# A change to a kernel

A Trainium2 kernel in raw Bass for eight cores. Each change is traced through the code before it is run; then its result is given, and at the end why.

## The inputs

From the reference program:

~~~python
kernel_name = 'mk_prb_d1_jaxref_1024_1404c6'
def setup_inputs(seed: int = 0):
    np.random.seed(seed)
    _w = jnp.asarray
    def _L0_attn_setup():
        import jax, jax.numpy as jnp
        import numpy as np
        D_MODEL = 1024
        N_HEADS = 16
        D_LATENT = 256
        HEAD_DIM = D_MODEL // N_HEADS
        def apply_rope(x):
            B, T, H, D = x.shape
            inv_freq = 1.0 / 10000.0 ** (jnp.arange(0, D, 2, dtype=jnp.float32) / D)
            t = jnp.arange(T, dtype=jnp.float32)
            freqs = t[:, None] * inv_freq[None, :]
            sin_f = jnp.sin(freqs)[None, :, None, :]
            cos_f = jnp.cos(freqs)[None, :, None, :]
            x1, x2 = jnp.split(x, 2, axis=-1)
            return jnp.concatenate([x1 * cos_f - x2 * sin_f, x1 * sin_f + x2 * cos_f], axis=-1)
        key = jax.random.key(seed)
        ks = jax.random.split(key, 10)
        B, T = (4, 4096)
        s = lambda fan_in: 1.0 / np.sqrt(fan_in)
        return {'x': jax.random.normal(ks[0], (B, T, D_MODEL), dtype=jnp.float32), 'Wq': jax.random.normal(ks[1], (D_MODEL, D_MODEL), dtype=jnp.float32) * s(D_MODEL), 'bq': jnp.zeros((D_MODEL,), jnp.float32), 'Wdown': jax.random.normal(ks[2], (D_MODEL, D_LATENT), dtype=jnp.float32) * s(D_MODEL), 'bdown': jnp.zeros((D_LATENT,), jnp.float32), 'Wup': jax.random.normal(ks[3], (D_LATENT, 2 * D_MODEL), dtype=jnp.float32) * s(D_LATENT), 'bup': jnp.zeros((2 * D_MODEL,), jnp.float32), 'Wout': jax.random.normal(ks[4], (D_MODEL, D_MODEL), dtype=jnp.float32) * s(D_MODEL), 'bout': jnp.zeros((D_MODEL,), jnp.float32)}
    _L0_attn_in = _L0_attn_setup()
    def _L0_ffn_setup():
        import jax, jax.numpy as jnp
        import numpy as np
        B, S, D, E = (2, 2048, 1024, 8)
        key = jax.random.key(seed)
        ks = jax.random.split(key, 5)
        x = jax.random.normal(ks[0], (B, S, D), dtype=jnp.float32)
        router_w = jax.random.normal(ks[1], (E, D), dtype=jnp.float32) * 0.02
        router_b = jnp.zeros((E,), dtype=jnp.float32)
        expert_w = jax.random.normal(ks[2], (E, D, D), dtype=jnp.float32) * 0.02
        expert_b = jnp.zeros((E, D), dtype=jnp.float32)
        return {'x': x, 'router_w': router_w, 'router_b': router_b, 'expert_w': expert_w, 'expert_b': expert_b}
    _L0_ffn_in = _L0_ffn_setup()
    _d = {
        "L0_attn_x": _L0_attn_in["x"],
        "L0_attn_Wq": _L0_attn_in["Wq"],
        "L0_attn_bq": _L0_attn_in["bq"],
        "L0_attn_Wdown": _L0_attn_in["Wdown"],
        "L0_attn_bdown": _L0_attn_in["bdown"],
        "L0_attn_Wup": _L0_attn_in["Wup"],
        "L0_attn_bup": _L0_attn_in["bup"],
        "L0_attn_Wout": _L0_attn_in["Wout"],
        "L0_attn_bout": _L0_attn_in["bout"],
        "L0_ffn_router_w": _L0_ffn_in["router_w"],
        "L0_ffn_router_b": _L0_ffn_in["router_b"],
        "L0_ffn_expert_w": _L0_ffn_in["expert_w"],
        "L0_ffn_expert_b": _L0_ffn_in["expert_b"],
    }
    _x0 = _d["L0_attn_x"]
    _d["L0_attn_x"] = jax.random.normal(jax.random.fold_in(jax.random.key(seed), 1), (8, 4096, 1024), dtype=_x0.dtype)
    del _x0
    return _d
~~~

## The kernel

This version passes the check below. Parts that the changes do not touch are left out, as marked.

~~~python
import numpy as np
import concourse.bass as bass
import concourse.mybir as mybir
from concourse.bass_utils import run_bass_kernel_spmd
F32 = mybir.dt.float32
BF16 = mybir.dt.bfloat16
I32 = mybir.dt.int32
AF = mybir.ActivationFunctionType
ALU = mybir.AluOpType
AX = mybir.AxisListType
NCORES = 8
T_ALL = 4096
TOK = 256
NT = T_ALL // TOK
NTILE = 39
EROWS = 4096
TABROWS = 8 * EROWS + 128
def build_core():
    nc = bass.Bass("TRN2", target_bir_lowering=False)
    def din(name, shape, dt=F32):
        return nc.dram_tensor(name, shape, dt, kind="ExternalInput").ap()
    x_d = din("x", [T_ALL, 1024])
    xT_d = din("xT", [NT, 128, 2048])
    wq_d = din("wq", [4, 128, 2048])
    wdn_d = din("wdn", [128, 2048])
    wk_d = din("wk", [128, 2048])
    wv_d = din("wv", [128, 2048])
    wo_d = din("wo", [2, 128, 4096])
    exw_d = din("exw", [16, 128, 4096])
    rwT_d = din("rwT", [128, 256])
    bq_d = din("bq", [128, 8])
    bk_d = din("bk", [128, 8])
    bv_d = din("bv", [128, 8])
    bdn_d = din("bdn", [128, 2])
    exb_d = din("exb", [8, 1024])
    bo_d = din("bo", [1, 1024])
    rb_d = din("rb", [128, 8])
    out_d = nc.dram_tensor("out", [T_ALL + 256, 1024], F32, kind="ExternalOutput").ap()
    xs_d = nc.dram_tensor("xs", [T_ALL + 1, 1024], BF16).ap()
    tab_d = nc.dram_tensor("tab", [TABROWS, 2], I32).ap()
    EXP0 = 16512
    cur = [EXP0 + 8 * 16384]
    def at(name, shape, dt, offset):
        return nc.alloc_sbuf_tensor_at(name, shape, dt, offset=offset)
    def new(name, shape, dt):
        n = 1
        for s in shape[1:]:
            n *= s
        n *= 2 if dt == BF16 else 4
        o = cur[0]
        cur[0] += (n + 31) // 32 * 32
        assert cur[0] <= 229368, cur[0]
        return at(name, shape, dt, o)
    def hi(c):
        return EXP0 + 8192 * c + 4096
    wx = [at("wx%d" % c, [128, 4096], BF16, EXP0 + 8192 * c) for c in range(16)]
    x0b = [at("x0b%d" % g, [128, 1024], F32, hi(g)) for g in range(2)]
    xT = [at("xT%d" % r, [128, 1024], F32, hi(2 + r)) for r in range(2)]
    wq = [at("wq%d" % b, [128, 2048], BF16, hi(4 + b)) for b in range(4)]
    wk = at("wk_sb", [128, 2048], BF16, hi(8))
    wv = at("wv_sb", [128, 2048], BF16, hi(9))
    wdn = at("wdn_sb", [128, 2048], BF16, hi(10))
    xnT = at("xnT", [128, 2048], BF16, hi(11))
    xn = at("xn", [128, 2048], BF16, hi(12))
    x1b = [at("x1b%d" % g, [128, 1024], F32, hi(13 + g)) for g in range(2)]
    M0 = hi(15)
# ... lines 67 to 76 left out
    tri8 = at("tri8", [128, 64], F32, M0 + 2976)
    wo = new("wo_sb", [128, 8192], BF16)
    x2b = [new("x2b%d" % g, [128, 1024], F32) for g in range(2)]
    x3b = [new("x3b%d" % g, [128, 1024], F32) for g in range(2)]
# ... lines 81 to 89 left out
    lat = new("lat", [128, 512], BF16)
    exb9 = new("exb9", [128, 1024], BF16)
    idbf = new("idbf", [128, 128], BF16)
    umat = new("umat", [128, 128], BF16)
# ... lines 94 to 133 left out
    par39 = new("par39", [128, NTILE], F32)
    idf = new("idf", [128, NTILE], F32)
    gate = new("gate", [128, NTILE], F32)
    idxg = new("idxg", [128, NTILE], I32)
    idxs = new("idxs", [128, NTILE], I32)
    fill = at("fill", [128, 512], I32, sf_off(nc, sf))
    OT0 = sf_off(nc, oT[0])
    irow = at("irow", [128, 128], F32, OT0)
    onesf = at("onesf", [128, 128], F32, OT0 + 512)
    c32 = at("c32", [128, 32], F32, OT0 + 1536)
    jm = at("jm", [128, 128], F32, OT0 + 1664)
    je = at("je", [128, 32], F32, OT0 + 2176)
    rsum = at("rsum", [128, 8], F32, OT0 + 2304)
    dif8 = at("dif8", [128, 64], F32, OT0 + 2560)
    pr8 = at("pr8", [128, 128], F32, OT0 + 2816)
    QS0 = sf_off(nc, qs)
    KS0 = sf_off(nc, ks)
    VS0 = sf_off(nc, vs)
    NG = 6
    xga = [at("xga%d" % b, [128, 1024], BF16, hi(11) + 2048 * b) for b in range(2)]
    xg = [at("xg%d" % b, [128, 1024], BF16, (QS0 if b < 3 else VS0) + 2048 * (b % 3))
          for b in range(NG)]
    xgT = [at("xgT%d" % b, [128, 1024], BF16, KS0 + 2048 * b) for b in range(2)]
    mrow = new("mrow", [64, 256], I32)
    midf = at("midf", [64, 128], F32, M0 + 1280)
    mgf = at("mgf", [64, 128], F32, M0 + 1792)
    X2O = sf_off(nc, x2b[0])
    yb = [at("y%d" % b, [128, 1024], F32, X2O + 4096 * b) for b in range(4)]
    meta_f = meta[:].bitcast(F32)
    mrow_f = mrow[:].bitcast(F32)
    from contextlib import ExitStack
    with ExitStack() as st:
        e = st.enter_context
        ps = e(nc.psum_tensor("ps", [128, 4096], F32))
        ps_bf = ps[:].bitcast(BF16)
        def sem(n):
            return e(nc.semaphore(n))
        g_const = sem("g_const")
        d_x = [sem("d_x%d" % b) for b in range(4)]
        d_o = [sem("d_o%d" % b) for b in range(4)]
        d_xt0 = sem("d_xt0")
        d_xt = sem("d_xt")
        d_xs = sem("d_xs")
        d_zero = sem("d_zero")
        d_xq = sem("d_xq")
        d_xk = sem("d_xk")
        d_xv = sem("d_xv")
        d_small = sem("d_small")
        d_rw = sem("d_rw")
        d_exb = sem("d_exb")
        d_wdn = sem("d_wdn")
        d_wq = [sem("d_wq%d" % b) for b in range(4)]
        d_wk = sem("d_wk")
        d_wv = sem("d_wv")
        d_wo = sem("d_wo")
        d_elo = sem("d_elo")
        d_ehi = sem("d_ehi")
        d_tab = sem("d_tab")
        d_scat = sem("d_scat")
        d_meta = sem("d_meta")
        d_ga = [sem("d_ga%d" % b) for b in range(2)]
        d_g = [sem("d_g%d" % b) for b in range(NG)]
        d_y = [sem("d_y%d" % b) for b in range(4)]
        p_rw = sem("p_rw")
        p_lat = sem("p_lat")
        p_gt = sem("p_gt")
        p_q = sem("p_q")
        p_av = sem("p_av")
        p_k = sem("p_k")
        p_v = sem("p_v")
        p_xt = sem("p_xt")
        p_rp = sem("p_rp")
        p_s = sem("p_s")
        p_vt = sem("p_vt")
        p_lg = sem("p_lg")
        p_rk = sem("p_rk")
        p_op = sem("p_op")
        p_meta = sem("p_meta")
        p_gx = sem("p_gx")
        p_y = sem("p_y")
        a_lat = sem("a_lat")
        a_rstd = sem("a_rstd")
        a_ava = sem("a_ava")
        a_avb = sem("a_avb")
        a_apply = sem("a_apply")
        a_v = sem("a_v")
        a_rp = sem("a_rp")
        a_exp = sem("a_exp")
        a_vst = sem("a_vst")
        a_gexp = sem("a_gexp")
# ... lines 224 to 240 left out
        v_idx = sem("v_idx")
        v_y = sem("v_y")
        block = e(nc.Block())
        def re(a, pat, **kw):
            return a.rearrange(pat, **kw)
        def bank(b, n=512):
            return ps[:, 512 * b:512 * b + n]
        LG0 = 7 * 512 + 256
# ... lines 249 to 251 left out
        def blocks(t):
            return re(t[:], "p (s c t) -> p s c t", s=7, c=8)
        @block.gpsimd
        def _(gpsimd):
            def iota(out, pat, base=0, cm=0):
                return gpsimd.iota(out, pat, base=base, channel_multiplier=cm,
                                   allow_small_or_imprecise_dtypes=True)
            def wload(dst, src, s):
                gpsimd.dma_start(out=dst, in_=src).then_inc(s, 16)
# ... lines 261 to 275 left out
            gpsimd.drain()
            gpsimd.iota(fl[:, :, 0], [[0, 2], [1, 128]], base=T_ALL,
                        channel_multiplier=0)
            gpsimd.drain().then_inc(g_const, 1)
# ... lines 280 to 285 left out
            for r in range(2):
                wload(wo[:, 4096 * r:4096 * r + 4096], wo_d[r], d_wo)
            gpsimd.wait_ge(v_const, 1)
            wload(exb9[0:8, :], exb_d, d_exb)
            wload(exb9[8:9, :], bo_d, d_exb)
            def elo(c):
                wload(wx[c][:, 0:2048], exw_d[c][:, 0:2048], d_elo)
            def ehi(c):
                wload(wx[c][:, 2048:4096], exw_d[c][:, 2048:4096], d_ehi)
            def scatter(i):
                gpsimd.wait_ge(v_slot, i + 1)
                for g in range(2):
                    c = 2 * i + g
                    gpsimd.indirect_dma_start(
                        out=tab_d[:, :],
                        out_offset=bass.IndirectOffsetOnAxis(ap=sloti[:, c:c + 1], axis=0),
                        in_=meta[:, 2 * c:2 * c + 2], in_offset=None).then_inc(d_scat, 16)
            def gather(j):
                dst = xga[j] if j < 2 else xg[(j - 2) % NG]
                s = d_ga[j] if j < 2 else d_g[(j - 2) % NG]
                gpsimd.indirect_dma_start(
                    out=dst[:], out_offset=None, in_=xs_d[:, :],
                    in_offset=bass.IndirectOffsetOnAxis(ap=idxg[:, j:j + 1], axis=0),
                ).then_inc(s, 16)
            gpsimd.wait_ge(d_tab, 32)
            for i in range(NT):
                scatter(i)
                if i >= 1:
                    gpsimd.wait_ge(d_xv, 32 * (i + 1))
                if 1 <= i <= 13:
                    elo(i - 1)
                if 11 <= i <= 13:
                    elo(i + 2)
                if i == NT - 2:
                    gpsimd.wait_ge(d_o[0], 32 * 4)
                    ehi(0)
                    ehi(1)
                    gpsimd.wait_ge(p_rp, NT)
                    ehi(2)
                    ehi(3)
                    gpsimd.wait_ge(d_xs, 16 * NT)
                    ehi(12)
            gpsimd.wait_ge(d_scat, 32 * NT)
            gpsimd.wait_ge(v_tab, 1)
            gpsimd.indirect_dma_start(
                out=mrow[0:NTILE, :], out_offset=None,
                in_=re(tab_d, "(t p) two -> t (p two)", p=128),
                in_offset=bass.IndirectOffsetOnAxis(ap=rowi[0:NTILE, 0:1], axis=0),
            ).then_inc(d_meta, 16)
            gpsimd.wait_ge(p_lat, NT)
            ehi(10)
            gpsimd.wait_ge(d_o[1], 32 * 4)
            ehi(13)
            ehi(14)
            gpsimd.wait_ge(d_zero, 16)
            gpsimd.wait_ge(v_idx, 1)
            gpsimd.wait_ge(p_q, 4 * NT)
            gather(0)
            gather(1)
            ehi(4)
            ehi(5)
            gpsimd.wait_ge(p_s, 2 * NT)
            for j in range(2, 5):
                gather(j)
            gpsimd.wait_ge(p_v, 2 * NT)
            for c in range(6, 10):
                ehi(c)
            gpsimd.wait_ge(p_vt, 2 * NT)
            for j in range(5, 8):
                gather(j)
            gpsimd.wait_ge(p_meta, 1)
            ehi(15)
            gpsimd.wait_ge(p_gx, 2)
            ehi(11)
            for j in range(NTILE):
                if j >= 2 and j + NG < NTILE:
                    gpsimd.wait_ge(p_gx, j + 1)
                    gather(j + NG)
                gpsimd.wait_ge(v_y, j + 1)
                if j == 0:
                    for b in range(2, 4):
                        gpsimd.wait_ge(d_o[b], 32 * 4)
                if j >= 2:
                    gpsimd.wait_ge(d_y[(j - 2) % 4], 16 * ((j - 2) // 4 + 1))
                gpsimd.indirect_dma_start(
                    out=out_d[:, :],
                    out_offset=bass.IndirectOffsetOnAxis(ap=idxs[:, j:j + 1], axis=0),
                    in_=yb[j % 4][:], in_offset=None,
                    compute_op=ALU.add).then_inc(d_y[j % 4], 16)
            for b in range(4):
                gpsimd.wait_ge(d_y[b], 16 * ((NTILE - 1 - b) // 4 + 1))
        @block.vector
        def _(vector):
            tt = vector.tensor_tensor
            vector.memset(onesb[:], 1.0)
            vector.memset(onesf[:], 1.0 / 1024.0)
            vector.memset(epsc[:], 1e-5)
            vector.memset(tabi[:], 0)
            vector.memset(exb9[:], 0.0)
            vector.memset(ghT[:], 0.0)
            for b in range(3):
                vector.memset(ghx[b][:], 0.0)
            vector.drain()
            for b in range(3):
                vector.memset(re(ghx[b][:], "p (g c) -> p g c", g=2)[:, :, 8:9], 1.0)
            vector.drain().then_inc(v_const, 1)
            vector.wait_ge(g_const, 1)
            vector.tensor_scalar(out=idbf[:], in0=irow[:], scalar1=icol[:, 0:1],
                                 scalar2=None, op0=ALU.is_equal)
            vector.tensor_scalar(out=utri[:], in0=irow[:], scalar1=icol[:, 0:1],
                                 scalar2=None, op0=ALU.is_gt)
            vector.tensor_scalar(out=c32[:], in0=c32[:], scalar1=icol[:, 0:1],
                                 scalar2=None, op0=ALU.is_equal)
            vector.tensor_scalar(out=umat[:], in0=jm[:], scalar1=icol[:, 0:1],
                                 scalar2=None, op0=ALU.is_equal)
            vector.tensor_scalar(out=emat[:], in0=je[:], scalar1=icol[:, 0:1],
                                 scalar2=-1.0e9, op0=ALU.is_equal, op1=ALU.mult)
            vector.tensor_scalar(out=tri8[:], in0=dif8[:], scalar1=0.0,
                                 scalar2=None, op0=ALU.is_ge)
            vector.tensor_copy(out=par39[:], in_=pr8[:, 0:NTILE])
            vector.tensor_scalar(out=id32[:], in0=irow[0:64, 0:64], scalar1=icol[0:64, 0:1],
                                 scalar2=None, op0=ALU.is_equal)
            vector.drain()
            vector.tensor_reduce(out=sel[:], in_=re(c32[:], "p (c e) -> p e c", c=4),
                                 axis=AX.X, op=ALU.add)
            vector.drain().then_inc(v_const, 1)
            def stats_half(i, g):
                if g == 0:
                    vector.wait_ge(d_x[i % 4], 32 * (i // 4 + 1))
                for s in range(2):
                    vector.bn_stats(out=stats[:, 12 * g + 6 * s:12 * g + 6 * s + 6],
                                    in_=xb[i % 4][g][:, 512 * s:512 * s + 512])
            def stats_aggr():
                vector.drain()
                for g in range(2):
                    vector.bn_aggr(out=mv[:, 2 * g:2 * g + 2],
                                   in_=stats[:, 12 * g:12 * g + 12])
                vector.drain().then_inc(v_stats, 1)
            def neg_mean(i):
                vector.wait_ge(a_rstd, i + 1)
                vector.scalar_tensor_tensor(
                    out=negb[:], in0=re(mv[:], "p (g two) -> p g two", two=2)[:, :, 0],
                    scalar=-1.0, in1=rinv[:], op0=ALU.mult,
                    op1=ALU.mult).then_inc(v_negb, 1)
            def xnt_evac(i):
                for g in range(2):
                    vector.wait_ge(p_xt, 2 * i + g + 1)
                    vector.tensor_copy(
                        out=re(xnT[:], "p (k t) -> p k t", k=8)[:, :, 128 * g:128 * g + 128],
                        in_=re(ps_bf[:, 1024 * g:1024 * (1 + g)],
                               "p (k t) -> p k t", k=8)).then_inc(v_xt, 1)
            def routing1(i):
                l3 = re(lg[:], "p (g e) -> p g e", g=2)
                v3 = re(val[:], "p (g e) -> p g e", g=2)
                vector.wait_ge(p_lg, i + 1)
                tt(out=l3, in0=re(ps[:, LG0:LG0 + 16], "p (g e) -> p g e", g=2),
                   in1=rinv[:].unsqueeze(2).broadcast_to([128, 2, 8]), op=ALU.mult)
                vector.drain()
                tt(out=l3, in0=l3, in1=rbt[:].unsqueeze(1).broadcast_to([128, 2, 8]),
                   op=ALU.add)
                vector.drain()
                vector.tensor_reduce(out=mxl[:], in_=l3, axis=AX.X, op=ALU.max)
                vector.drain()
                tt(out=l3, in0=l3, in1=mxl[:].unsqueeze(2).broadcast_to([128, 2, 8]),
                   op=ALU.subtract)
                vector.drain().then_inc(v_lg, 1)
                vector.scalar_tensor_tensor(out=val[:], in0=lg[:], scalar=0.0, in1=w8[:],
                                            op0=ALU.is_ge, op1=ALU.mult)
                vector.drain()
                vector.tensor_reduce(out=vm[:], in_=v3, axis=AX.X, op=ALU.max)
                vector.drain()
                tt(out=re(oh[:], "p (g e) -> p g e", g=2), in0=v3,
                   in1=vm[:].unsqueeze(2).broadcast_to([128, 2, 8]), op=ALU.is_equal)
                vector.drain().then_inc(v_oh, 1)
            def routing2(i):
                t3 = re(t1[:], "p (g e) -> p g e", g=2)
                o3 = re(oh[:], "p (g e) -> p g e", g=2)
                gate = re(meta_f, "p (c two) -> p c two", two=2)[:, 2 * i:2 * i + 2, 1]
                vector.wait_ge(p_rk, i + 1)
                tt(out=t3, in0=re(ps[:, RK0:RK0 + 16], "p (g e) -> p g e", g=2),
                   in1=base[:].unsqueeze(1).broadcast_to([128, 2, 8]), op=ALU.add)
                vector.wait_ge(a_gexp, i + 1)
                vector.tensor_reduce(out=den[:], in_=re(gex[:], "p (g e) -> p g e", g=2),
                                     axis=AX.X, op=ALU.add)
                vector.drain()
                tt(out=t3, in0=t3, in1=o3, op=ALU.mult)
                vector.reciprocal(out=gate, in_=den[:])
                tt(out=base[:], in0=base[:], in1=ps[:, TOT0:TOT0 + 8], op=ALU.add)
                vector.drain()
                vector.tensor_reduce(out=slotf[:], in_=t3, axis=AX.X, op=ALU.add)
                if i >= 3:
                    vector.wait_ge(p_gt, i - 2)
                tt(out=re(ghx[i % 3][:], "p (g c) -> p g c", g=2)[:, :, 0:8], in0=o3,
                   in1=gate.unsqueeze(2).broadcast_to([128, 2, 8]), op=ALU.mult)
                vector.drain()
                vector.tensor_copy(out=sloti[:, 2 * i:2 * i + 2], in_=slotf[:])
                vector.drain().then_inc(v_slot, 1)
            def proj_evac(b, dst, bias):
                d4 = re(blocks(dst)[:, 0:7:2, 2 * b:2 * b + 2, :], "p s c t -> p c s t")
                return tt(out=d4,
                          in0=re(bank(b), "p (c s t) -> p c s t", c=2, s=4),
                          in1=bias[:, 2 * b:2 * b + 2].unsqueeze(2).unsqueeze(3)
                          .broadcast_to([128, 2, 4, 64]), op=ALU.add)
            def sm1(i, h):
                s3 = re(bank(h), "p (o c) -> p o c", c=32)
                vector.wait_ge(p_s, 2 * i + h + 1)
                vector.tensor_reduce(out=mx16[h][:], in_=s3, axis=AX.X, op=ALU.max)
                vector.drain()
                if i == 0 and h == 0:
                    vector.wait_ge(d_tab, 32)
                if 2 * i + h >= 1:
                    vector.wait_ge(a_exp, 2 * i + h)
                tt(out=re(sf[:], "p (o c) -> p o c", c=32), in0=s3,
                   in1=mx16[h][:].unsqueeze(2).broadcast_to([128, 16, 32]),
                   op=ALU.subtract).then_inc(v_sub, 1)
            def sm2(i, h):
                p3 = re(pe[h][:], "p (o c) -> p o c", c=32)
                vector.wait_ge(a_exp, 2 * i + h + 1)
                vector.tensor_reduce(out=s16[:], in_=p3, axis=AX.X, op=ALU.add)
                vector.drain()
                vector.reciprocal(out=r16[:], in_=s16[:])
                vector.drain()
                tt(out=p3, in0=p3, in1=r16[:].unsqueeze(2).broadcast_to([128, 16, 32]),
                   op=ALU.mult)
                vector.drain()
                if i > 0:
                    vector.wait_ge(p_av, 2 * (i - 1) + h + 1)
                vector.transpose(out=pT[h][:], in_=pe[h][:]).then_inc(v_pt, 1)
            OPB = [[3, 2], [6, 4]]
            def op_evac(i, h, n):
                xs_ = xb[i % 4][h][:, 512 * n:512 * n + 512]
                ob = OPB[h][n] if i < NT - 1 else 2 * h + n
                vector.wait_ge(p_op, 4 * i + 2 * h + n + 1)
                tt(out=xs_, in0=bank(ob), in1=xs_, op=ALU.add).then_inc(v_op, 1)
            def tile_table():
                tm = re(tmpt[:, 0:256], "p (e m) -> p e m", e=8)
                vector.tensor_scalar(out=n8[:], in0=w8[:, 0:8], scalar1=-8.0,
                                     scalar2=float(EROWS), op0=ALU.add, op1=ALU.mult)
                vector.drain()
                tt(out=n8[:], in0=base[:], in1=n8[:], op=ALU.add)
                vector.drain()
                tt(out=tm, in0=n8[:].unsqueeze(2).broadcast_to([128, 8, 32]),
                   in1=i128[:].unsqueeze(1).broadcast_to([128, 8, 32]), op=ALU.is_gt)
                vector.drain()
                vector.tensor_reduce(out=tl8[:], in_=tm, axis=AX.X, op=ALU.add)
                vector.drain()
                vector.tensor_scalar(out=tl8[:], in0=tl8[:], scalar1=1.0, scalar2=None,
                                     op0=ALU.max)
                vector.drain()
                t8 = re(tmpt[:, 0:64], "p (e f) -> p e f", e=8)
                tt(out=t8, in0=tl8[:].unsqueeze(1).broadcast_to([128, 8, 8]),
                   in1=re(tri8[:], "p (e f) -> p e f", e=8), op=ALU.mult)
                vector.drain()
                vector.tensor_reduce(out=ce8[:], in_=t8, axis=AX.X, op=ALU.add)
                vector.drain()
                vector.tensor_scalar(out=gec[:], in0=ce8[:], scalar1=icol[:, 0:1],
                                     scalar2=None, op0=ALU.is_le)
                tj = re(tmpt[0:1, 0:8 * NTILE], "p (j e) -> p j e", e=8)
                tt(out=tj, in0=iota39[0:1, :].unsqueeze(2).broadcast_to([1, NTILE, 8]),
                   in1=ce8[0:1, :].unsqueeze(1).broadcast_to([1, NTILE, 8]), op=ALU.is_ge)
                vector.drain()
                vector.tensor_reduce(out=ejc[:], in_=gec[:], axis=AX.X, op=ALU.add)
                vector.tensor_reduce(out=ej[0:1, :], in_=tj, axis=AX.X, op=ALU.add)
                vector.drain()
                tt(out=gec[:], in0=gec[:], in1=tl8[:], op=ALU.mult)
                vector.tensor_scalar(out=tabi[0:1, 0:NTILE], in0=ej[0:1, :], scalar1=7.0,
                                     scalar2=512.0, op0=ALU.min, op1=ALU.mult)
                vector.drain()
                vector.tensor_reduce(out=csc[:], in_=gec[:], axis=AX.X, op=ALU.add)
                vector.drain()
                tt(out=csc[:], in0=icol[:], in1=csc[:], op=ALU.subtract)
                vector.drain()
                vector.scalar_tensor_tensor(out=csc[:], in0=ejc[:], scalar=32.0,
                                            in1=csc[:], op0=ALU.mult, op1=ALU.add)
                vector.drain()
                vector.tensor_scalar(out=rowi[:], in0=csc[:], scalar1=256.0, scalar2=None,
                                     op0=ALU.min)
                vector.drain().then_inc(v_tab, 1)
            def meta_rows():
                vector.wait_ge(d_meta, 16)
                mr = re(mrow[0:NTILE, :], "p (t two) -> p t two", two=2)
                mf = re(mrow_f[0:NTILE, :], "p (t two) -> p t two", two=2)
                vector.tensor_copy(out=midf[0:NTILE, :], in_=mr[:, :, 0])
                vector.tensor_copy(out=mgf[0:NTILE, :], in_=mf[:, :, 1])
                vector.drain().then_inc(v_meta, 1)
            def meta_cols():
                vector.wait_ge(p_meta, 1)
                vector.tensor_copy(out=idf[:], in_=ps[:, 3584:3584 + NTILE])
                vector.tensor_copy(out=gate[:], in_=ps[:, 3648:3648 + NTILE])
                vector.drain()
                vector.tensor_scalar(out=idxg[:], in0=idf[:], scalar1=float(T_ALL),
                                     scalar2=None, op0=ALU.min)
                vector.scalar_tensor_tensor(out=cs[:], in0=idf[:], scalar=float(T_ALL),
                                            in1=par39[:], op0=ALU.is_ge, op1=ALU.mult)
                vector.drain()
                tt(out=idxs[:], in0=idf[:], in1=cs[:], op=ALU.add)
                vector.drain().then_inc(v_idx, 1)
            def y_evac(j):
                vector.wait_ge(p_y, j + 1)
                if j == 0:
                    vector.wait_ge(d_o[2], 32 * 4)
                if j == 2:
                    vector.wait_ge(d_o[3], 32 * 4)
                if j >= 4:
                    vector.wait_ge(d_y[j % 4], 16 * (j // 4))
                vector.tensor_scalar(out=yb[j % 4][:], in0=bank(2 * (j % 3), 1024),
                                     scalar1=gate[:, j:j + 1], scalar2=None,
                                     op0=ALU.mult).then_inc(v_y, 1)
            stats_half(0, 0)
            stats_half(0, 1)
            stats_aggr()
            r3 = re(rT[:], "p (k e) -> p k e", k=8)[:, :, 0:8]
            vector.wait_ge(d_rw, 16)
            vector.tensor_reduce(out=rsum[:], in_=re(r3, "p k e -> p e k"),
                                 axis=AX.X, op=ALU.add).then_inc(v_rw, 1)
            neg_mean(0)
            vector.wait_ge(p_rw, 1)
            tt(out=r3, in0=r3, in1=ps[:, 1536:1544].unsqueeze(1).broadcast_to([128, 8, 8]),
               op=ALU.subtract).then_inc(v_rw, 1)
            xnt_evac(0)
            vector.wait_ge(d_small, 16 * 5)
            routing1(0)
            for i in range(NT + 1):
                if i > 0:
                    vector.wait_ge(p_gt, i)
                    vector.tensor_copy(out=ghT[0:32, :],
                                       in_=ps_bf[0:32, GT0:GT0 + 256]).then_inc(v_ght, 1)
                if i < NT:
                    for b in range(4):
                        vector.wait_ge(p_q, 4 * i + b + 1)
                        proj_evac(b, qs, bq).then_inc(v_q, 1)
                        if b == 0:
                            routing2(i)
                    if i == 0:
                        stats_half(1, 0)
# ... lines 621 to 627 left out
                    if i + 1 < NT:
                        xnt_evac(i + 1)
                    else:
                        tile_table()
                    if i + 2 < NT:
# ... lines 633 to 636 left out
                        op_evac(i - 1, 0, 0)
                    if i + 1 < NT:
                        routing1(i + 1)
                    if i > 0:
                        op_evac(i - 1, 0, 1)
                    sm1(i, 0)
                    sm1(i, 1)
                    if i + 2 < NT:
                        neg_mean(i + 2)
                    if i == NT - 1:
                        meta_rows()
                    if i > 0:
                        op_evac(i - 1, 1, 0)
                    if i == NT - 1:
                        meta_cols()
                    if i > 0:
                        op_evac(i - 1, 1, 1)
                    sm2(i, 0)
                    sm2(i, 1)
                else:
                    y_evac(0)
                    y_evac(1)
                    for h in range(2):
                        for n in range(2):
                            op_evac(i - 1, h, n)
            for j in range(2, NTILE):
                y_evac(j)
        @block.scalar
        def _(scalar):
            def rstd(i):
                scalar.wait_ge(v_stats, i + 1)
                scalar.activation(out=lnv[:],
                                  in_=re(mv[:], "p (g two) -> p g two", two=2)[:, :, 1],
                                  func=AF.Ln, bias=epsc[:, 0:1])
                scalar.drain()
                if i > 0:
                    scalar.wait_ge(v_oh, i)
                scalar.activation(out=rinv[:], in_=lnv[:], func=AF.Exp,
                                  scale=-0.5).then_inc(a_rstd, 1)
            def apply(i):
                scalar.wait_ge(v_negb, i + 1)
                if i > 0:
                    scalar.wait_ge(p_xt, 2 * i)
                    scalar.wait_ge(d_xs, 16 * i)
                for g in range(2):
                    scalar.activation(out=xn[:, 1024 * g:1024 * g + 1024],
                                      in_=xb[i % 4][g][:],
                                      func=AF.Identity, scale=rinv[:, g:g + 1],
                                      bias=negb[:, g:g + 1]).then_inc(a_apply, 1)
            def rp_evac(i):
                scalar.wait_ge(p_rp, i + 1)
                if i > 0:
                    scalar.wait_ge(p_lg, i)
                scalar.copy(out=rp[:], in_=bank(2, 256)).then_inc(a_rp, 1)
            def gate_exp(i):
                scalar.wait_ge(v_lg, i + 1)
                if i > 0:
                    scalar.wait_ge(v_slot, i)
                scalar.activation(out=gex[:], in_=lg[:], func=AF.Exp).then_inc(a_gexp, 1)
            def gx_evac(j):
                scalar.wait_ge(p_gx, j + 1)
                if j >= 2:
                    scalar.wait_ge(p_y, j - 1)
                b = 6 + j % 2
                scalar.copy(out=xgT[j % 2][:], in_=ps_bf[:, 1024 * b:1024 * b + 1024]
                            ).then_inc(a_gx, 1)
            def av_evac(i, h, s):
                scalar.wait_ge(p_av, 2 * i + h + 1)
                if i > 0:
                    scalar.wait_ge(p_op, 4 * (i - 1) + 2 * h + 2)
                for hl in range(2):
                    ins = scalar.copy(
                        out=re(oT[h][64 * hl:64 * hl + 64, :], "p (c j t) -> p c j t",
                               c=8, j=2),
                        in_=re(ps[64 * hl:64 * hl + 64, 2048:4096],
                               "p (t j l c) -> p l c j t", j=2, l=2, c=8)[:, hl])
                ins.then_inc(s, 1)
# ... lines 714 to 733 left out
            for i in range(NT + 1):
                if i < NT:
# ... lines 736 to 745 left out
                    if i + 1 < NT:
                        apply(i + 1)
                else:
                    gx_evac(0)
                    gx_evac(1)
                if i > 0:
                    av_evac(i - 1, 0, a_ava)
                if i < NT:
                    for r in range(2):
                        scalar.wait_ge(p_v, 2 * i + r + 1)
                        if i > 0 and r == 0:
                            scalar.wait_ge(p_vt, 2 * i)
                        for c in range(4 * r, 4 * r + 4):
# ... lines 759 to 790 left out
        def _(tensor):
            mm = tensor.matmul
            def xnt(i):
                for g in range(2):
                    tensor.wait_ge(a_apply, 2 * i + g + 1)
                    for k in range(8):
                        o = 1024 * g + 128 * k
                        ins = tensor.transpose(
                            out=ps_bf[:, o:o + 128],
                            in_=xn[:, 1024 * g + 128 * k:1024 * g + 128 * k + 128],
                            identity=idbf[:])
                    ins.then_inc(p_xt, 1)
# ... lines 803 to 815 left out
            def logits(i):
                tensor.wait_ge(a_rp, i + 1)
                for g in range(2):
                    ins = mm(out=ps[:, LG0 + 8 * g:LG0 + 8 * g + 8],
                             lhsT=rp[:, 128 * g:128 * g + 128], rhs=sel[:],
                             start=True, stop=True)
                ins.then_inc(p_lg, 1)
            def ranks(i):
                tensor.wait_ge(v_oh, i + 1)
                mm(out=ps[:, RK0:RK0 + 8], lhsT=utri[:], rhs=oh[:, 0:8],
                   start=True, stop=True)
                mm(out=ps[:, RK0 + 8:RK0 + 16], lhsT=utri[:], rhs=oh[:, 8:16],
                   start=True, stop=False)
                mm(out=ps[:, RK0 + 8:RK0 + 16], lhsT=onesb[:], rhs=oh[:, 0:8],
                   start=False, stop=True)
                mm(out=ps[:, TOT0:TOT0 + 8], lhsT=onesb[:], rhs=oh[:, 0:8],
                   start=True, stop=False)
                mm(out=ps[:, TOT0:TOT0 + 8], lhsT=onesb[:], rhs=oh[:, 8:16],
                   start=False, stop=True).then_inc(p_rk, 1)
            def av(i, h):
                for o in range(16):
                    for a in range(4):
                        c0 = 512 * (4 + a) + 32 * o
                        ins = mm(out=ps[:, c0:c0 + 32],
                                 lhsT=vst[h][32 * a:32 * a + 32, 128 * o:128 * o + 128],
                                 rhs=pT[h][32 * a:32 * a + 32, 32 * o:32 * o + 32],
                                 start=True, stop=True, tile_position=(32 * a, 0))
                ins.then_inc(p_av, 1)
            def pair(t, h, tk):
                c0 = 1536 * h + tk
                return t[64 * h:64 * h + 64, c0:c0 + 31 * 64 + 1:64]
            OPB = [[3, 2], [6, 4]]
            def outproj(i, h, n, lo, hi_):
                ob = bank(OPB[h][n] if i < NT - 1 else 2 * h + n)
                for k in range(lo, hi_):
                    if k == 0:
                        mm(out=ob, lhsT=ghT[:, 128 * h:128 * h + 128],
                           rhs=exb9[:, 512 * n:512 * n + 512], start=True, stop=False)
                    else:
                        w0 = 1024 * (k - 1) + 512 * n
                        ins = mm(out=ob, lhsT=oT[h][:, 128 * k - 128:128 * k],
                                 rhs=wo[:, w0:w0 + 512], start=False, stop=(k == 8))
                if hi_ == 9:
                    ins.then_inc(p_op, 1)
            def scores(i, h, part):
                for o in range(8 * part, 8 * part + 8):
                    for a in range(4):
                        tk = 16 * a + o
                        ins = mm(out=ps[32 * a:32 * a + 32, 512 * h + 32 * o:512 * h + 32 * o + 32],
                                 lhsT=pair(qs, h, tk), rhs=pair(ks, h, tk),
                                 start=False, stop=(o == 15), skip_group_check=True,
                                 tile_position=(64 * h, 32 * a))
                if part == 1:
                    ins.then_inc(p_s, 1)
            def vtrans(i, h, part):
                for o in range(8 * part, 8 * part + 8):
                    for a in range(4):
                        tk = 16 * a + o
                        ins = tensor.transpose(
                            out=ps_bf[32 * a:32 * a + 32,
                                      1024 * (2 + h) + 64 * o:1024 * (2 + h) + 64 * o + 64],
                            in_=pair(vs, h, tk),
                            identity=idbf[64 * h:64 * h + 64, 64 * h:64 * h + 64],
                            tile_position=(64 * h, 32 * a))
                if part == 1:
                    ins.then_inc(p_vt, 1)
            def gx(j):
                if j < 2:
                    tensor.wait_ge(d_ga[j], 16)
                else:
                    tensor.wait_ge(d_g[(j - 2) % NG], 16 * ((j - 2) // NG + 1))
                    tensor.wait_ge(a_gx, j - 1)
                src = xga[j] if j < 2 else xg[(j - 2) % NG]
                for k in range(8):
                    o = 1024 * (6 + j % 2) + 128 * k
                    ins = tensor.transpose(out=ps_bf[:, o:o + 128],
                                           in_=src[:, 128 * k:128 * k + 128],
                                           identity=idbf[:])
                ins.then_inc(p_gx, 1)
            wreg = [tensor.alloc_register("woff%d" % q) for q in range(4)]
            def expert_tile(j):
# ... lines 897 to 920 left out
            for i in range(NT):
# ... lines 922 to 1029 left out
                if i > 0:
                    tensor.wait_ge(a_avb, i)
                else:
                    tensor.wait_ge(a_v, 2)
                if i + 1 < NT:
# ... lines 1035 to 1060 left out
            L = NT - 1
# ... lines 1062 to 1082 left out
            av(L, 1)
            tensor.wait_ge(v_y, 1)
            outproj(L, 0, 0, 0, 9)
            outproj(L, 0, 1, 0, 9)
            tensor.wait_ge(a_avb, NT)
            tensor.wait_ge(v_y, 2)
            outproj(L, 1, 0, 0, 9)
            gx(2)
            outproj(L, 1, 1, 0, 9)
            for j in range(2, NTILE):
# ... lines 1093 to 1097 left out
                    tensor.wait_ge(v_op, 4 * NT)
                if j >= 5:
                    tensor.wait_ge(v_y, j - 2)
                expert_tile(j)
        @block.sync
        def _(sync):
            def dma(dst, src, s, slow=False):
                sync.dma_start(out=dst, in_=src,
                               allow_slow_non_contiguous=slow).then_inc(s, 16)
            def xload(i):
                for g in range(2):
                    r0 = TOK * i + 128 * g
                    dma(xb[i % 4][g][:], x_d[r0:r0 + 128, :], d_x[i % 4])
            def xtload(i):
                sync.wait_ge(p_rp, i)
                for r in range(2):
                    dma(xT[r][:], xT_d[i][:, 1024 * r:1024 * r + 1024], d_xt)
            def xsstore(i):
                sync.wait_ge(a_apply, 2 * (i + 1))
                dma(re(xs_d[TOK * i:TOK * (i + 1), :], "(g p) n -> p g n", p=128),
                    re(xn[:], "p (g n) -> p g n", g=2), d_xs)
            def swap(t, s):
                v = re(t[:], "p (s n) -> p s n", s=7)
                dma(v[0:64, 1:4:2], v[64:128, 0:3:2], s)
                dma(v[64:128, 3:6:2], v[0:64, 4:7:2], s)
            def ostore(i, h):
                sync.wait_ge(v_op, 4 * i + 2 * h + 2)
                dma(out_d[TOK * i + 128 * h:TOK * i + 128 * h + 128, :],
                    xb[i % 4][h][:], d_o[i % 4])
            xload(0)
            sync.wait_ge(v_const, 1)
            dma(xs_d[T_ALL:T_ALL + 1, :], exb9[64:65, :], d_zero)
            sync.wait_ge(g_const, 1)
            dma(re(tab_d[0:8 * EROWS, :], "(q j) two -> q (j two)", q=128), fill[:], d_tab)
            dma(re(tab_d[8 * EROWS:TABROWS, :], "(q j) two -> q (j two)", q=1),
                fill[0:1, 0:256], d_tab)
            sync.wait_ge(d_wq[0], 16)
            xload(1)
            xsstore(0)
            sync.wait_ge(d_wq[2], 16)
            xtload(1)
            sync.wait_ge(d_wv, 16)
            xload(2)
            for i in range(NT):
                sync.wait_ge(v_q, 4 * (i + 1))
                swap(qs, d_xq)
                sync.wait_ge(v_k, 4 * (i + 1))
                swap(ks, d_xk)
                sync.wait_ge(a_v, 2 * (i + 1))
                swap(vs, d_xv)
                if i + 2 < NT:
                    xtload(i + 2)
                if i + 1 < NT:
                    xsstore(i + 1)
                if i >= 1:
                    ostore(i - 1, 0)
                    ostore(i - 1, 1)
                if i + 3 < NT:
                    if i >= 1:
                        sync.wait_ge(d_o[(i - 1) % 4], 32 * ((i - 1) // 4 + 1))
                    xload(i + 3)
            ostore(NT - 1, 0)
            ostore(NT - 1, 1)
            for b in range(4):
                sync.wait_ge(d_o[b], 32 * 4)
    return nc
def release(engine, values):
    for v in values:
        engine.free_register(engine.get_value_cache().lower(v))
def sf_off(nc, t):
    return t.manual_sbuf_range[0]
def kernel(L0_attn_x, L0_attn_Wq, L0_attn_bq, L0_attn_Wdown, L0_attn_bdown,
# ... lines 1170 to 1174 left out
    bup = np.asarray(L0_attn_bup).reshape(16, 2, 64)
    def rows(w):
        k = w.shape[0] // 128
        return c_(w.reshape(k, 128, -1).transpose(1, 0, 2).reshape(128, -1))
    wq = np.asarray(L0_attn_Wq)
    wo = np.asarray(L0_attn_Wout)
    shared = {
        "wq": c_(np.stack([rows(wq[:, 256 * b:256 * b + 256]) for b in range(4)])),
        "wdn": rows(np.asarray(L0_attn_Wdown)),
        "wk": rows(wup[:, :, 0, :].reshape(256, 1024)),
        "wv": rows(wup[:, :, 1, :].reshape(256, 1024)),
        "wo": c_(np.stack([rows(wo[0:512]), rows(wo[512:1024])])),
        "exw": c_(np.asarray(L0_ffn_expert_w).reshape(8, 2, 512, 8, 128)
                  .transpose(1, 3, 4, 0, 2).reshape(16, 128, 4096)),
# ... lines 1189 to 1199 left out
    for c in range(NCORES):
        m = dict(shared)
        xc = np.asarray(L0_attn_x)[c]
        m["x"] = c_(xc)
        m["xT"] = c_(xc.reshape(NT, TOK, 8, 128).transpose(0, 3, 2, 1).reshape(NT, 128, 2048))
        in_maps.append(m)
    res = run_bass_kernel_spmd(nc, in_maps, core_ids=list(range(NCORES)))
    return np.stack([res.results[c]["out"][:T_ALL] for c in range(NCORES)], axis=0)
~~~

## The check

Each version is built for the chip and then run in the instruction-level simulator with its race detector on. The run must end, and the outputs must be finite and agree with the reference within bounds. A version can fail by a data race, a semaphore race, a deadlock, NaN or inf, wrong values, a read of memory that it has not written, or a refusal by the build. The simulator fills memory that was never written with NaN and refuses most reads of bytes that still belong to an earlier tile.

## Change 1, to the kernel above

~~~diff
--- before.py
+++ after.py
@@ -36,6 +36,7 @@
     bo_d = din("bo", [1, 1024])
     rb_d = din("rb", [128, 8])
     out_d = nc.dram_tensor("out", [T_ALL + 256, 1024], F32, kind="ExternalOutput").ap()
+    res_d = nc.dram_tensor("res", [T_ALL + 1, 1024], F32).ap()
     xs_d = nc.dram_tensor("xs", [T_ALL + 1, 1024], BF16).ap()
     tab_d = nc.dram_tensor("tab", [TABROWS, 2], I32).ap()
     EXP0 = 16512
@@ -158,6 +159,8 @@
     midf = at("midf", [64, 128], F32, M0 + 1280)
     mgf = at("mgf", [64, 128], F32, M0 + 1792)
     X2O = sf_off(nc, x2b[0])
+    WO0 = sf_off(nc, wo)
+    xa = [at("xa%d" % b, [128, 1024], F32, WO0 + 4096 * b) for b in range(4)]
     yb = [at("y%d" % b, [128, 1024], F32, X2O + 4096 * b) for b in range(4)]
     meta_f = meta[:].bitcast(F32)
     mrow_f = mrow[:].bitcast(F32)
@@ -193,6 +196,8 @@
         d_meta = sem("d_meta")
         d_ga = [sem("d_ga%d" % b) for b in range(2)]
         d_g = [sem("d_g%d" % b) for b in range(NG)]
+        d_xa = [sem("d_xa%d" % b) for b in range(4)]
+        v_ya = sem("v_ya")
         d_y = [sem("d_y%d" % b) for b in range(4)]
         p_rw = sem("p_rw")
         p_lat = sem("p_lat")
@@ -337,7 +342,7 @@
             gpsimd.wait_ge(d_o[1], 32 * 4)
             ehi(13)
             ehi(14)
-            gpsimd.wait_ge(d_zero, 16)
+            gpsimd.wait_ge(d_zero, 32)
             gpsimd.wait_ge(v_idx, 1)
             gpsimd.wait_ge(p_q, 4 * NT)
             gather(0)
@@ -357,21 +362,40 @@
             ehi(15)
             gpsimd.wait_ge(p_gx, 2)
             ehi(11)
+            def rows(j):
+                gpsimd.indirect_dma_start(
+                    out=xa[j % 4][:], out_offset=None, in_=res_d[:, :],
+                    in_offset=bass.IndirectOffsetOnAxis(ap=idxg[:, j:j + 1], axis=0),
+                ).then_inc(d_xa[j % 4], 16)
+            order = [2, 0, 3, 1] + list(range(4, NTILE))
+            def scatter_rows(j):
+                k = order.index(j)
+                if k >= 2:
+                    p = order[k - 2]
+                    gpsimd.wait_ge(d_y[p % 4], 16 * (p // 4 + 1))
+                gpsimd.indirect_dma_start(
+                    out=out_d[:, :],
+                    out_offset=bass.IndirectOffsetOnAxis(ap=idxs[:, j:j + 1], axis=0),
+                    in_=yb[j % 4][:], in_offset=None).then_inc(d_y[j % 4], 16)
             for j in range(NTILE):
                 if j >= 2 and j + NG < NTILE:
                     gpsimd.wait_ge(p_gx, j + 1)
                     gather(j + NG)
-                gpsimd.wait_ge(v_y, j + 1)
-                if j == 0:
-                    for b in range(2, 4):
+                if j == 1:
+                    gpsimd.wait_ge(p_op, 4 * NT)
+                    for b in range(4):
                         gpsimd.wait_ge(d_o[b], 32 * 4)
+                    for q in (2, 0, 3, 1):
+                        rows(q)
                 if j >= 2:
-                    gpsimd.wait_ge(d_y[(j - 2) % 4], 16 * ((j - 2) // 4 + 1))
-                gpsimd.indirect_dma_start(
-                    out=out_d[:, :],
-                    out_offset=bass.IndirectOffsetOnAxis(ap=idxs[:, j:j + 1], axis=0),
-                    in_=yb[j % 4][:], in_offset=None,
-                    compute_op=ALU.add).then_inc(d_y[j % 4], 16)
+                    gpsimd.wait_ge(v_y, j + 1)
+                    scatter_rows(j)
+                    if j < 4:
+                        gpsimd.wait_ge(v_ya, j - 1)
+                        scatter_rows(j - 2)
+                        rows(j + 2)
+                    if j + 4 < NTILE:
+                        rows(j + 4)
             for b in range(4):
                 gpsimd.wait_ge(d_y[b], 16 * ((NTILE - 1 - b) // 4 + 1))
         @block.vector
@@ -588,9 +612,19 @@
                     vector.wait_ge(d_o[3], 32 * 4)
                 if j >= 4:
                     vector.wait_ge(d_y[j % 4], 16 * (j // 4))
-                vector.tensor_scalar(out=yb[j % 4][:], in0=bank(2 * (j % 3), 1024),
-                                     scalar1=gate[:, j:j + 1], scalar2=None,
-                                     op0=ALU.mult).then_inc(v_y, 1)
+                if j < 2:
+                    vector.tensor_scalar(out=yb[j % 4][:], in0=bank(2 * (j % 3), 1024),
+                                         scalar1=gate[:, j:j + 1], scalar2=None,
+                                         op0=ALU.mult).then_inc(v_y, 1)
+                else:
+                    vector.wait_ge(d_xa[j % 4], 16 * (j // 4 + 1))
+                    vector.scalar_tensor_tensor(
+                        out=yb[j % 4][:], in0=bank(2 * (j % 3), 1024),
+                        scalar=gate[:, j:j + 1], in1=xa[j % 4][:],
+                        op0=ALU.mult, op1=ALU.add).then_inc(v_y, 1)
+            def y_add(j):
+                vector.wait_ge(d_xa[j], 16)
+                tt(out=yb[j][:], in0=yb[j][:], in1=xa[j][:], op=ALU.add).then_inc(v_ya, 1)
             stats_half(0, 0)
             stats_half(0, 1)
             stats_aggr()
@@ -661,6 +695,8 @@
                             op_evac(i - 1, h, n)
             for j in range(2, NTILE):
                 y_evac(j)
+                if j < 4:
+                    y_add(j - 2)
         @block.scalar
         def _(scalar):
             def rstd(i):
@@ -1122,11 +1158,13 @@
                 dma(v[64:128, 3:6:2], v[0:64, 4:7:2], s)
             def ostore(i, h):
                 sync.wait_ge(v_op, 4 * i + 2 * h + 2)
-                dma(out_d[TOK * i + 128 * h:TOK * i + 128 * h + 128, :],
+                dma(res_d[TOK * i + 128 * h:TOK * i + 128 * h + 128, :],
                     xb[i % 4][h][:], d_o[i % 4])
             xload(0)
             sync.wait_ge(v_const, 1)
             dma(xs_d[T_ALL:T_ALL + 1, :], exb9[64:65, :], d_zero)
+            dma(re(res_d[T_ALL:T_ALL + 1, :], "o (p n) -> (o p) n", p=2),
+                exb9[64:66, :].bitcast(F32), d_zero)
             sync.wait_ge(g_const, 1)
             dma(re(tab_d[0:8 * EROWS, :], "(q j) two -> q (j two)", q=128), fill[:], d_tab)
             dma(re(tab_d[8 * EROWS:TABROWS, :], "(q j) two -> q (j two)", q=1),
~~~

### Trace

1. Hunks in order.
- New DRAM tensor `res_d`, [4097, 1024] F32.
- `xa[0..3]`, [128, 1024] F32, laid at `WO0 + 4096 * b`, over `wo`.
- New semaphores `d_xa[0..3]` and `v_ya`.
- gpsimd waits `d_zero` for 32 in place of 16.
- gpsimd tail: `rows(j)` gathers residual rows into `xa[j % 4]`; `scatter_rows(j)` is a plain scatter to `out_d` replacing the accumulating one, in the order 2, 0, 3, 1, 4, 5 and so on. The waits `v_y` for j = 0 and 1 go, and a wait `p_op` for 64 comes in.
- `y_evac(j)` for j >= 2 becomes `scalar_tensor_tensor` with `xa`; `y_add` handles 0 and 1.
- `ostore` writes `res_d` in place of `out_d`; a second DMA zeroes row 4096 of `res_d`.

2. Space and legality. `wo` is [128, 8192] BF16, which is 16384 bytes per partition; four `xa` tiles of 4096 bytes are 16384 exactly. No `new` call is added, so `cur` does not grow. The new vector operand set is one PSUM input (`bank(2 * (j % 3), 1024)`), one SBUF tensor, one SBUF pointer scalar and an SBUF output. The Trainium skill's PSUM page permits a VectorE instruction one tensor input from PSUM, so this is legal. All start at partition 0.

3. Zero row. The source `exb9[64:66, :].bitcast(F32)` has shape [2, 512]; the destination, row 4096 split by `p=2`, is also [2, 512]. `vector.memset(exb9[:], 0.0)` precedes the drain that raises `v_const` to 1, and sync waits for it. gpsimd writes only rows 0 to 8 of `exb9`. Both DMAs add 16 to `d_zero`, and the wait is for the full 32, so both have landed before any gather.

4. Does anything still read `wo` when `rows` overwrites it? At j = 1 gpsimd runs `gpsimd.wait_ge(p_op, 4 * NT)`, which is 64. Each tile gives four increments, one per `outproj` with `hi_ == 9`, attached to its last matmul. Matmuls complete in program order, so at 64 all `wo` reads have ended. The early `wload` writes came before those matmuls.

5. Is `res_d` complete before `rows(2)`? The loop `for b in range(4): gpsimd.wait_ge(d_o[b], 32 * 4)` stands directly before it. Each buffer b serves four token tiles with two DMAs each: 4 × 2 × 16 = 128. All 4096 rows are stored, and row 4096 by step 3. `idxg` is capped at 4096, so a gather stays inside 4097 rows.

6. Could the wait at j = 1 close a cycle? `p_op` = 64 needs `v_y` 1 and 2, `a_avb` and `gx(2)`. `y_evac(0)` and `y_evac(1)` take the branch without `d_xa`. `gather(2)` was issued well before the tail loop. `d_o[3]` = 128 needs `v_op` 64, which vector gives after `y_evac(1)`, and sync's `ostore`. None of them needs a tail scatter. `expert_tile` is partly left out; its body is untouched, and `v_y` still rises once per tile.

7. First trips by hand.
- j = 0: no action.
- j = 1: rows 2, 0, 3, 1; each `d_xa` goes to 16.
- Vector: `y_evac(2)` waits `d_xa[2]` >= 16 and sets `v_y` 3; `y_add(0)` waits `d_xa[0]` >= 16 and sets `v_ya` 1; then `y_evac(3)` and `y_add(1)`.
- gpsimd j = 2: `gather(8)` after `p_gx` 3; `v_y` 3; scatter 2 (k = 0); `v_ya` 1; scatter 0 (k = 1); `rows(4)` into `xa[0]`; `rows(6)` into `xa[2]`.
- j = 3: `v_y` 4; scatter 3 waits `d_y[2]` 16; `v_ya` 2; scatter 1 waits `d_y[0]` 16; rows 5 and 7.
- Vector `y_evac(4)`: `d_y[0]` 16 (scatter 0 landed) and `d_xa[0]` 32.
Every `xa` slot is refilled only after the increment of the instruction that read it: `v_ya` 1 for slot 0, `v_y` 3 for slot 2, `v_ya` 2 for slot 1, `v_y` 4 for slot 3.

8. Middle and last trips. j = 10: `v_y` 11, scatter 10 waits `d_y[0]` >= 48 (tile 8), then `rows(14)` into `xa[2]`, just read by `y_evac(10)`. `y_evac(14)` waits `d_xa[2]` 16 × 4 = 64; tiles 2, 6, 10 and 14 give 64. j = 34 issues `rows(38)`; later trips issue none. The final `d_y` counts are 160, 160, 160 and 144, matching 10, 10, 10 and 9 scatters.

9. Can two DMAs fill one count? `rows(j+4)` is issued only after vector consumed the previous count on that semaphore. Scatter j+4 needs `v_y` from `y_evac(j+4)`, which waited for scatter j. For `d_y[0]`, gpsimd's wait for 16 at scatter 1 also precedes scatter 4. At most one DMA per semaphore is in flight.

10. `y_add(0)` reads and rewrites `yb[0]`, written by `y_evac(0)` on the same engine, with no drain printed. Is that write known complete? The Trainium skill's VectorE page says that the per-op DRAIN does not make a same-engine read-after-write safe, so a chain is needed. Tensor waits `v_y` 1 before `outproj(L, 0, 0)` and `v_y` 2 before `outproj(L, 1, 0)`; vector's last `op_evac` calls wait for the `p_op` increments that follow. Completion of both writes reaches vector through `p_op` before `y_evac(2)`.

11. Plain scatters in new order: can two in flight hit one row? Each token has one expert slot, so real rows are distinct. Padding ids are 4096 + position, with `par39` separating tiles; its generator is left out, but 256 spare rows and the old wait on j - 2 imply alternating 0 and 128. Scatters 2 and 0 run together, and so do 0 with 3, 3 with 1 and 1 with 4. Pairs (2, 0) and (3, 1) share parity.

12. Following that: a clash needs padding at the same position in both tiles. Padding stands only in an expert's last tile or in unused tail tiles. With 4096 tokens and eight random router rows of nearly equal norm, expert 0 holds about 512 tokens with a spread of some tens, so tiles 0, 1 and 2 are full. Neither pair then has two padded members. This is data-dependent but has a wide margin. From tile 4 on, in-flight neighbours alternate parity as before.

13. Does an indirect destination of `out_d[:, :]` count as the whole tensor? `scatter(i)` in the passing code issues two plain indirect writes to `tab_d[:, :]` with no wait between them, so overlap is judged by rows.

14. Values. Old: residual in `out`, plus gate × y by DMA add. New: gate × y + residual in fp32, written once. Real rows take the same row from `idxg` and `idxs`. Every row below 4096 is written by exactly one scatter; spare rows are cut by `[:T_ALL]`.

15. `yb[2]` and `yb[3]` lie over `x3b`; the wait `d_o[3]` 128 at j == 2 is kept. `yb[0]` and `yb[1]` keep `d_o[2]` at j == 0. The need to order scatters on `out_d` after `ostore` also drops, since `ostore` is now on another tensor.

16. Weighing. No certain fault appears. The riskiest new access is the gather into `xa` over `wo`, closed by `gpsimd.wait_ge(p_op, 4 * NT)`; next is the same-parity pair of scatters, harmless at the expected expert counts. The forecast is a pass.

Verdict before the run: it passes the check (chance of passing: 86 in 100).

### Result

The version passed the check.

## Why change 1 passed

A near version failed with a data race:

~~~text
RaceCondition: Single-core race (core 0)
READ(out) without proper synchronization with prior op WRITE(out) that updates d_y0 to 32, but this READ only waited on d_y0 >= 16. Both are SDMA packets (numbered per (queue, engine) ring, over the whole run, in the order their producers registered them): prior is packet #97 on SWDGE queue 0 (qPoolDynamic) engine 9; current is packet #98 on SWDGE queue 0 (qPoolDynamic) engine 9: same ring (engine 9), but no packet from #97 up to (not including) #98 carries DMB, and a bit on the later packet itself orders nothing before it. Remedy: DMB on the earlier packet (or one between them) if the produce [cut]
[cut]
~~~

From that version to this one (the hunks that bear on the fault; 4 others are left out):

~~~diff
--- before.py
+++ after.py
@@ -37,4 +37,5 @@
     rb_d = din("rb", [128, 8])
     out_d = nc.dram_tensor("out", [T_ALL + 256, 1024], F32, kind="ExternalOutput").ap()
+    res_d = nc.dram_tensor("res", [T_ALL + 1, 1024], F32).ap()
     xs_d = nc.dram_tensor("xs", [T_ALL + 1, 1024], BF16).ap()
     tab_d = nc.dram_tensor("tab", [TABROWS, 2], I32).ap()
@@ -363,14 +365,17 @@
             def rows(j):
                 gpsimd.indirect_dma_start(
-                    out=xa[(j - 2) % 4][:], out_offset=None, in_=out_d[:, :],
-                    in_offset=bass.IndirectOffsetOnAxis(ap=idxs[:, j:j + 1], axis=0),
-                ).then_inc(d_xa[(j - 2) % 4], 16)
-            def scatter_add(j):
-                gpsimd.wait_ge(v_y, j + 1)
+                    out=xa[j % 4][:], out_offset=None, in_=res_d[:, :],
+                    in_offset=bass.IndirectOffsetOnAxis(ap=idxg[:, j:j + 1], axis=0),
+                ).then_inc(d_xa[j % 4], 16)
+            order = [2, 0, 3, 1] + list(range(4, NTILE))
+            def scatter_rows(j):
+                k = order.index(j)
+                if k >= 2:
+                    p = order[k - 2]
+                    gpsimd.wait_ge(d_y[p % 4], 16 * (p // 4 + 1))
                 gpsimd.indirect_dma_start(
                     out=out_d[:, :],
                     out_offset=bass.IndirectOffsetOnAxis(ap=idxs[:, j:j + 1], axis=0),
-                    in_=yb[j % 4][:], in_offset=None,
-                    compute_op=ALU.add).then_inc(d_y[j % 4], 16)
+                    in_=yb[j % 4][:], in_offset=None).then_inc(d_y[j % 4], 16)
             for j in range(NTILE):
                 if j >= 2 and j + NG < NTILE:
@@ -381,16 +386,13 @@
                     for b in range(4):
                         gpsimd.wait_ge(d_o[b], 32 * 4)
-                    for q in range(2, 6):
+                    for q in (2, 0, 3, 1):
                         rows(q)
-                if j == 2:
-                    scatter_add(0)
-                    scatter_add(1)
                 if j >= 2:
                     gpsimd.wait_ge(v_y, j + 1)
-                    gpsimd.wait_ge(d_y[(j - 2) % 4], 16 * ((j - 2) // 4 + 1))
-                    gpsimd.indirect_dma_start(
-                        out=out_d[:, :],
-                        out_offset=bass.IndirectOffsetOnAxis(ap=idxs[:, j:j + 1], axis=0),
-                        in_=yb[j % 4][:], in_offset=None).then_inc(d_y[j % 4], 16)
+                    scatter_rows(j)
+                    if j < 4:
+                        gpsimd.wait_ge(v_ya, j - 1)
+                        scatter_rows(j - 2)
+                        rows(j + 2)
                     if j + 4 < NTILE:
                         rows(j + 4)
@@ -1152,9 +1159,11 @@
             def ostore(i, h):
                 sync.wait_ge(v_op, 4 * i + 2 * h + 2)
-                dma(out_d[TOK * i + 128 * h:TOK * i + 128 * h + 128, :],
+                dma(res_d[TOK * i + 128 * h:TOK * i + 128 * h + 128, :],
                     xb[i % 4][h][:], d_o[i % 4])
             xload(0)
             sync.wait_ge(v_const, 1)
             dma(xs_d[T_ALL:T_ALL + 1, :], exb9[64:65, :], d_zero)
+            dma(re(res_d[T_ALL:T_ALL + 1, :], "o (p n) -> (o p) n", p=2),
+                exb9[64:66, :].bitcast(F32), d_zero)
             sync.wait_ge(g_const, 1)
             dma(re(tab_d[0:8 * EROWS, :], "(q j) two -> q (j two)", q=128), fill[:], d_tab)
~~~

It could most easily break where gpsimd issues a gather directly behind a scatter. In the near version `rows` gathered from `out_d`, the tensor the scatters write. At j = 4 it waited `d_y[2]` for 16, scattered tile 4 (raising `d_y[0]` to 32), then issued `rows(8)`. The largest wait on `d_y[0]` so far was 16; the wait for 32 came at j = 6. That matches the message: READ(out) against the WRITE(out) that "updates d_y0 to 32", adjacent packets on one ring. The message does not name the reader; `rows(8)` is likely. The bytes are likely spare rows shared by padding of tiles 4 and 8, since that gather used `idxs`; that overlap is not run separately.

The rule, in the message and in the Trainium skill's DMA page: one queue or engine does not order a later DMA after an earlier one's writes; a wait for the full completion count does.

Here `in_=res_d[:, :]` with `idxg` removes every read of `out_d`, since the accumulating scatter is gone too. `ostore` fills `res_d`, and all four `gpsimd.wait_ge(d_o[b], 32 * 4)` precede the first `rows`. Remaining scatter pairs are writes to `out_d`, kept at most two deep by `order[k - 2]`.

The trace in hindsight. Steps 5 and 14 decided it: `res_d` is complete at `d_o` 128 before any gather, and each row below 4096 is written by one scatter, with no read of `out_d`. Step 15 notes that the stores now go to another tensor. Step 11 rests on the left-out generator of `par39`, and step 12 on an estimate of expert counts; step 6 relies on the partly left-out `expert_tile`. The pass settles for the check's inputs that scatters 2 with 0 and 3 with 1 raise no race, and that the `wo` overlay and `yb` rewrite are ordered in the simulator. It does not settle other expert counts or the chip.

To carry over. When an accumulating scatter is replaced by gather, add and plain scatter, check whether a gather reads the tensor that a scatter still in flight writes, padding rows included; a wait for that scatter's full count orders them, and a separate source tensor removes the overlap.
